# A change to a kernel

A Trainium2 kernel in raw Bass. Each change is traced through the code before it is run; then its result is given, and at the end why.

## The inputs

The reference program's inputs, by name, type and shape:

~~~text
x: float32 [8, 256, 256]
ctx_2048: float32 [8, 77, 512]
mask_BxS2_ik0: int32 [8, 77]
g_xattn: float32 [2]
g_ffn: float32 [2]
L0_xattn_b: float32 [1]
L0_ffn_gate_w: float32 [64, 256]
L0_ffn_gate_bias: float32 [64]
L0_ffn_Wg: float32 [64, 176, 256]
L0_ffn_Wu: float32 [64, 176, 256]
L0_ffn_Wd: float32 [64, 256, 176]
L0_ffn_Sg: float32 [352, 256]
L0_ffn_Su: float32 [352, 256]
L0_ffn_Sd: float32 [256, 352]
L1_xattn_w_qkv: float32 [768, 256]
L1_xattn_w_proj: float32 [256, 256]
L1_xattn_b_proj: float32 [256]
L1_ffn_norm_w: float32 [256]
L1_ffn_w1: float32 [1024, 256]
L1_ffn_w3: float32 [1024, 256]
L1_ffn_w2: float32 [256, 1024]
L1_ffn_gate_w: float32 [8, 256]
L1_ffn_a1: float32 [8, 16, 256]
L1_ffn_b1: float32 [8, 1024, 16]
L1_ffn_a3: float32 [8, 16, 256]
L1_ffn_b3: float32 [8, 1024, 16]
L1_ffn_a2: float32 [8, 16, 1024]
L1_ffn_b2: float32 [8, 256, 16]
~~~

## The kernel

This version passes the check below. Parts that the changes do not touch are left out, as marked.

~~~python
from contextlib import ExitStack
import concourse.bass as bass
from concourse import mybir
F32 = mybir.dt.float32
F32R = mybir.dt.float32r
BF16 = mybir.dt.bfloat16
FP16 = mybir.dt.float16
I32 = mybir.dt.int32
ALU = mybir.AluOpType
ACT = mybir.ActivationFunctionType
AX = mybir.AxisListType.X
P = 128
BATCH, SEQ, D = 8, 256, 256
T = BATCH * SEQ
NT = T // P
TB = SEQ // P
DC = D // P
NKEY = 77
LN_EPS, RMS_EPS = 1e-5, 1e-6
NEG, FAR = -1e30, 3e38
H0, DH0 = 8, 32
# ... lines 22 to 33 left out
E0, I0, TOPK = 64, 176, 8
# ... lines 35 to 41 left out
NBLK = T * TOPK // P + E0
# ... lines 43 to 45 left out
YB = TOPK
# ... lines 47 to 55 left out
XG = 4
XS, YS = 8, 4
AHEAD_G = 5
class Chain:
# ... lines 60 to 63 left out
    def step(self, ins):
        ins.then_inc(self.sem, 1)
        self.k += 1
    def wait(self):
        self.eng.wait_ge(self.sem, self.base + self.k)
    def link(self, ins):
        self.step(ins)
        self.wait()
def after(eng, sem, count):
    if not (isinstance(count, int) and count <= 0):
        eng.wait_ge(sem, count)
def bass_flamingo(nc, A, out):
    with ExitStack() as ctx:
# ... lines 77 to 88 left out
        mv = sb("mv", [P, NT, 2])
# ... lines 90 to 93 left out
        rstd = sb("rstd", [P, NT])
# ... lines 95 to 105 left out
        slotG = sb("slotG", [P, NT * TOPK], I32)
# ... lines 107 to 110 left out
        veD = sb("veD", [P, 2, TB])
        r0D = sb("r0D", [P, 2, TB])
        r1D = sb("r1D", [P, 2, TB])
        rstdD = sb("rstdD", [P, 2, TB])
        done_row = sb("done_row", [1, E0], I32)
        free0 = nc.sbuf_bytes_remaining
        with ExitStack() as region:
# ... lines 118 to 133 left out
            top8 = s("top8", [P, NT, TOPK])
# ... lines 135 to 145 left out
            kv = s("kv", [P, NT, TOPK])
            slotI = s("slotI", [P, NT * TOPK], I32)
            blkI = s("blkI", [P, NT * TOPK], I32)
            blkH = s("blkH", [P, NT * TOPK, 2], FP16)
            parH = s("parH", [P, NT * TOPK, 2], FP16)
# ... lines 151 to 154 left out
            ohP = s("ohP", [P, OHS, TOPK, P], FP16)
            ohB = s("ohB", [P, OHS, TOPK, NBLK], FP16)
# ... lines 157 to 214 left out
        with ExitStack() as region:
            s = tensors(region)
            kA = s("kA", [P, BATCH * DC, HC0 * NKEY])
            vA = s("vA", [NKEY, BATCH, H0, DH0 + 1])
# ... lines 219 to 226 left out
            oA = s("oA", [P, H0, DH0])
# ... lines 228 to 261 left out
        ld_x = [sem(f"ld_x{g}") for g in range(XG)]
# ... lines 263 to 266 left out
        ve_ready, pow_ready = sem("ve_ready"), sem("pow_ready")
# ... lines 268 to 286 left out
        k_ld = [sem(f"k_ld{r}") for r in range(4)]
        k_red, k_used = sem("k_red"), sem("k_used")
        k_half = sem("k_half")
        HALF_ROWS = TOPK // 2
        def landed(b, r):
            return 16 * TOPK * (b // 2 + 1) - (16 * HALF_ROWS if b % 2 == 0 and r == 1 else 0)
# ... lines 293 to 321 left out
        def blocks(eng, body, extra=1, load=None):
            def one_pass(first, i, steps):
                if load:
                    load(first)
                for n in range(steps):
                    body(first + n, i, n)
# ... lines 328 to 333 left out
        def table(eng, row, first, n, low, high):
            _, values = nc.values_load_multi_w_load_instructions(
                row[0:1, bass.ds(first, n)], engines=[eng.engine], min_val=low, max_val=high,
                skip_runtime_bounds_check_because="the tables are clamped to these bounds when they are made")
            return values
        EARLY_B, LATE_B = slice(0, NT - 4), slice(NT - 4, NT)
        EARLY_E, LATE_E = slice(0, NT - 2 * TB), slice(NT - 2 * TB, NT)
        def inside(j):
            return not isinstance(j, int) or 0 <= j < NRUN
# ... lines 343 to 353 left out
        def values_at(b, r, rows, chunks):
            return v1[rows, r, chunks, :, 0:4:3, :]
        def unit_bank(b, j):
            n = len(FIRST_BANKS) if isinstance(b, int) and b == 0 else 1
            return FIRST_BANKS[j % n], j - n
        def unit_needs(j):
            return -1 if j < U_K else U_K - 1 if j < U_ROWS else U_Q if rows_of(j)[0] else U_K
        VALUES_AFTER = 2
        SCORE_BANKS = (0, 1, 7)
        def score_bank(k):
            return SCORE_BANKS[k % AHEAD]
        def last_in_bank(k):
            return k - AHEAD if k >= AHEAD else max(n for n in range(STEPS) if n % AHEAD == k) - STEPS
        def rows_of(j):
            is_q = 1 - (j - U_ROWS) % 2
            return 1 - is_q if j >= UNITS - 2 else is_q, 2 * ((j - U_ROWS) // 2)
        REC_AT, COPY_AT, DEN_AT, ATT_AT = 0, 3, 5, 6
        REDUCE_AT, SUMS_AT, VE_AT, RSTD_AT = (9, 11, 14, 16), (13, 18), 20, 28
        FIRST_REDUCE_AT, FIRST_SUMS_AT, FIRST_VE_AT = (11, 13, 16, 18), (15, 20), 22
        SECOND_REDUCE_AT, SECOND_SUMS_AT, SECOND_VE_AT, SECOND_RSTD_AT, SECOND_NORM_AT = (0, 1, 2, 3), (4, 4), 5, 8, 9
        PROJ_AT, RES_AT = ((6, 7), (9, 10)), (8, 11)
        E_VE_AT, E_POW_AT, E_RSTD_AT, E_NORM_AT = 12, 14, 18, (19, 20)
        E_TURN_AT, E_COPY_AT, E_LOGITS_AT, E_TAKE_AT = (23, 25), (24, 26), 27, 28
        ZERO_PIECES = 6
        E_SUMS = 1
        SELECT_AT = (1, 3, 4, 5, 6, 7, 9, 10, 12, 13, 14)
        HEAD_HIGH_AT, HEAD_HALF_AT, HEAD_TURN_AT, HEAD_RANKS_AT, HEAD_LOW_AT, HEAD_COPY_AT = 4, 19, 21, 23, 25, 27
        HEAD_BANK = 2
        E_VE, E_POW, E_NORMED, E_LOGITS, E_TAKEN, E_STEPS = 1, 2, (3, 4), 9, 10, 10
        SEL_LESS, SEL_EXP, SEL_DONE, SEL_STEPS = 1, 2, 3, 3
        def e_turned(b, r):
            return E_STEPS * b + (6 if last_batch(b) else 5 + 2 * r)
        def e_copied(b, r):
            return E_STEPS * b + (7 + r if last_batch(b) else 6 + 2 * r)
        LATE_TURN_AT, LATE_LOGITS_AT, LATE_EXP_AT = 1, 2, 5
        LATE_SELECT_AT = {4: (0,), 5: (1, 2, 3), 6: (4, 5, 6), 7: (7, 8, 9, 10)}
        def at_step(b, k):
            b, k = (b - 1, k + STEPS) if k < 0 else (b + 1, k - STEPS) if k >= STEPS else (b, k)
            return None if isinstance(b, int) and not 0 <= b < BATCH else (b, k)
# ... lines 393 to 395 left out
        def unit_at(b):
            return FIRST_UNIT_AT if isinstance(b, int) and b == 0 else UNIT_AT
        def to_come(b):
            return not isinstance(b, int) or b < BATCH
        def last_batch(b):
            return isinstance(b, int) and b + 1 == BATCH
# ... lines 402 to 411 left out
        def chunk_back(b, f, back):
            if f >= back:
                return b, f - back
            return None if isinstance(b, int) and b == 0 else (b - 1, f - back + FC1)
# ... lines 416 to 421 left out
        def _(sp):
            xv = A["x"].rearrange("(t p) d -> p t d", p=P)
            tiles = NT // XG
            sp.dma_start(x[:, 0:tiles, :], xv[:, 0:tiles, :]).then_inc(ld_x[0], 16)
# ... lines 426 to 429 left out
            sp.dma_start(x[:, tiles:2 * tiles, :], xv[:, tiles:2 * tiles, :]).then_inc(ld_x[1], 16)
            sp.wait_ge(a_zero, 1)
            for h in range(HC0):
                sp.dma_start(kA[h * DH0:(h + 1) * DH0, :, h * NKEY:(h + 1) * NKEY],
                             A["kA"][h].rearrange("d (n k) -> d n k", k=NKEY)).then_inc(ld_k, 16)
            for b in range(BATCH):
                sp.dma_start(vA[:, b, :, 0:DH0], A["ctx"][b][:, D:2 * D].rearrange("k (h d) -> k h d", h=H0)).then_inc(ld_a, 16)
            for g in range(2, XG):
                sp.dma_start(x[:, g * tiles:(g + 1) * tiles, :], xv[:, g * tiles:(g + 1) * tiles, :]).then_inc(ld_x[g], 16)
# ... lines 439 to 446 left out
            for g in range(XG):
# ... lines 448 to 521 left out
            for b in range(BATCH):
                if b == BATCH - 2:
                    sp.wait_ge(k_red, 2 * NT)
# ... lines 525 to 550 left out
        def _(pool):
# ... lines 552 to 555 left out
            own.step(pool.memset(vA[:, :, :, DH0:DH0 + 1], 1.0))
# ... lines 557 to 560 left out
                                        pattern=[[-1, P]], channel_multiplier=1))
            own.step(pool.affine_select(out=triu[:], in_=triu[:], compare_op=ALU.is_gt, fill=0.0, base=0,
                                        pattern=[[1, P]], channel_multiplier=-1))
            own.step(pool.affine_select(out=tri8[:], in_=tri8[:], compare_op=ALU.is_gt, fill=0.0, base=0,
                                        pattern=[[1, NG], [-1, NG]], channel_multiplier=0))
            own.step(pool.iota(iotaP[:], [[1, P]], base=0, channel_multiplier=0, allow_small_or_imprecise_dtypes=True))
            own.step(pool.iota(iotaB[:], [[1, NBLK]], base=0, channel_multiplier=0, allow_small_or_imprecise_dtypes=True))
            own.step(pool.iota(id1[:], [[P, NT]], base=1, channel_multiplier=1, allow_small_or_imprecise_dtypes=True))
            own.step(pool.iota(padv[:], [[1, 1]], base=T + 1, channel_multiplier=1, allow_small_or_imprecise_dtypes=True))
            own.step(pool.iota(blkno[:], [[P, 2]], base=0, channel_multiplier=1, allow_small_or_imprecise_dtypes=True))
            own.wait()
            pool.memset(r0[:], 0.0).then_inc(const_ready, 1)
            def power(phase, tiles):
                pool.wait_ge(ve_ready, phase + 1)
                pool.tensor_tensor(r0[:, tiles], ve[:, tiles], half[:, tiles], ALU.pow).then_inc(pow_ready, 1)
            pool.wait_ge(const_ready, 2)
            power(0, slice(0, NT // XG))
            power(1, slice(NT // XG, NT))
            power(2, EARLY_B)
            power(3, LATE_B)
            def shared_h(t, r, i):
                for f in range(2):
                    pool.wait_ge(s_silu, 2 * t + f + 1)
                    pool.wait_ge(s_u, 2 * t + f + 1)
                    after(pool, s_th, t)
                    pool.tensor_tensor(hC[:, f, :], sg[:, f, :], us[:, f, :], ALU.mult).then_inc(s_h, 1)
            def s_sum(t, r):
                pool.wait_ge(s_y, t + 1)
                pool.wait_ge(b_n, NT)
                rows = x[:, bass.ds(t, 1), :].rearrange("p t d -> p (t d)")
                pool.tensor_tensor(rows, rows, yC[:, r, :], ALU.add).then_inc(s_add, 1)
            def s_step(t, r, i):
                shared_h(t, r, i)
                if not (isinstance(t, int) and t == 0):
                    s_sum(t - 1, 1 - r)
            s_step(0, 0, 0)
            s_step(1, 1, 0)
# ... lines 598 to 614 left out
            pool.wait_ge(b_st, 16 * XG)
# ... lines 616 to 632 left out
            def gather_row(b, s, r, k):
                u = TOPK * (TB * b + r) + k
                q = TB * s + r
                pool.indirect_dma_start(out=yg[:, q, k, :], out_offset=None, in_=y_rows,
                                        in_offset=bass.IndirectOffsetOnAxis(ap=slotG[:, u:u + 1], axis=0)).then_inc(k_half if (b, r) == (0, 1) and k < HALF_ROWS else k_ld[q], 16)
            def gather_y(b, s, tiles=range(TB)):
                for r in tiles:
                    if b >= 2:
                        pool.wait_ge(k_red, 2 * (TB * (b - 2) + r + 1))
                    for k in range(TOPK):
                        gather_row(b, s, r, k)
            def gather_in_turn(b, n, step):
                r, k = n // TOPK, n % TOPK
                if k == 0:
                    pool.wait_ge(k_red, 2 * (TB * (b - 2) + r + 1))
# ... lines 648 to 657 left out
            def power_d(phase, s):
                pool.wait_ge(ve_ready, phase + 1)
                pool.tensor_tensor(r0D[:, s, :], veD[:, s, :], half[:, 0:2 * TB].rearrange("p (s t) -> p s t", s=2)[:, s, :], ALU.pow).then_inc(pow_ready, 1)
# ... lines 661 to 676 left out
            def e_power(b):
                pool.wait_ge(e_in, E_STEPS * b + E_VE)
                tiles = slice(TB * b, TB * (b + 1))
                pool.tensor_tensor(r0[:, tiles], ve[:, tiles], half[:, tiles], ALU.pow).then_inc(e_in, 1)
            def context(b, r):
                pool.wait_ge(d_ctx, 16 * b + 16)
                if not (isinstance(b, int) and b < 2):
# ... lines 684 to 701 left out
            GATHER_STEP = STEPS // (TB * TOPK)
            SUM_AFTER = (6, 10)
            def sum_rows(b, r):
                t, q = TB * b + r, TB * (b % 2) + r
                pool.wait_ge(k_ld[q], landed(b, r))
                pool.wait_ge(k_red, 2 * t)
# ... lines 708 to 710 left out
                after(pool, k_used, t - 2 * TB + 1)
                pool.tensor_tensor(ysum[:, q, :], yg[:, q, 0, :], yg[:, q, 1, :], ALU.add).then_inc(k_red, 2)
            def long_work(b, quarter):
                if b == BATCH - 3:
                    split(2 + quarter)
                if b == BATCH - 2 and quarter < 3:
                    split(6 + 2 * quarter)
                    split(7 + 2 * quarter)
                if last_batch(b) and quarter == 0:
                    f_rest_nT(0)
                    f_masks(0)
                if last_batch(b) and quarter == 2:
                    f_rest_lT(0)
            def pool_batch(b, s, i):
                if b == 0:
                    pool.wait_ge(k_red, 2 * TB)
                    for k in range(FIRST_GATHERS):
                        gather_row(2, 0, 0, k)
                    power_d(5, slice(1, 2))
                    for k in range(FIRST_GATHERS, TOPK):
                        gather_row(2, 0, 0, k)
                    for k in range(TOPK):
                        gather_row(2, 0, 1, k)
                if to_come(b + 1):
                    add_bias(b + 1)
                if b == 0:
                    spread_rec(0, 0)
                for n in range(TB * TOPK):
                    at = GATHER_STEP * n
                    if to_come(b + 3):
                        gather_in_turn(b + 3, n, STEPS * b + at)
                    if at in SUM_AFTER and b and to_come(b + 2):
                        sum_rows(b + 2, SUM_AFTER.index(at))
                    if at == (FIRST_VE_AT if b == 0 else VE_AT) and to_come(b + 2):
                        power_d(b + 6, slice(s, s + 1))
                    if at == E_POW_AT and b:
                        e_power(b - 1)
                    if (at + GATHER_STEP) % (TB * HG1) == 0:
                        g = at // (TB * HG1)
                        if b or g:
                            spread_rec(b, g)
                    if (n + 1) % 4 == 0:
                        long_work(b, n // 4)
                if to_come(b + 2):
                    context(b + 2, s)
                if b == BATCH - 2:
                    own.link(pool.memset(triE[:], 1.0))
                    pool.affine_select(out=triE[:], in_=triE[:], compare_op=ALU.is_gt, fill=0.0, base=0,
                                       pattern=[[1, E1], [-1, E1]], channel_multiplier=0).then_inc(const_ready, 1)
            def f_masks(b):
                pool.wait_ge(e_sel, SEL_DONE + SEL_STEPS * (TB * b >= EARLY_E.stop))
                after(pool, f_low, LOW_STEPS * b)
                tiles = slice(TB * b, TB * (b + 1))
                for kind in range(3):
                    pool.tensor_copy(maskS[:, kind, :, :].rearrange("p t (e r) -> p t e r", e=E1),
                                     selE[:, kind, tiles, :].unsqueeze(3).broadcast_to([P, TB, E1, R1]))
                pool.tensor_copy(maskS[:, 3, :, :], rho[:, tiles].unsqueeze(2).broadcast_to([P, TB, ER])).then_inc(f_low, 1)
            def f_rest_nT(b):
                pool.wait_ge(f_nT, NT_STEPS * b + NT_HIGH)
                after(pool, f_h, FC1 * (b - 1))
                pool.tensor_tensor(nTE[1][:, b % 2, :, :], nA[:, b % 2, :, :], nTE[0][:, b % 2, :, :].bitcast(F32), ALU.subtract).then_inc(f_nT, 1)
            def f_rest_lT(b):
                pool.wait_ge(f_low, LOW_STEPS * b + LOW_HIGH)
                after(pool, f_d, FC1 * (b - 1))
                pool.tensor_tensor(lT[1][:, b % 2, :, :, :], lF, lT[0][:, b % 2, :, :, :].bitcast(F32), ALU.subtract).then_inc(f_low, 1)
            power_d(4, slice(0, 1))
            for n in range(FIRST_GATHERS, NORM_GATHERS):
                gather_row(1, 1, *divmod(n, TOPK))
            pool.wait_ge(d_n, TB)
            split(0)
            split(1)
            pool.wait_ge(ld_d, 64)
            context(0, 0)
            for n in range(NORM_GATHERS, TB * TOPK):
                gather_row(1, 1, *divmod(n, TOPK))
            pool.wait_ge(d_gate, 1)
            add_bias(0)
            context(1, 1)
            for b in range(BATCH):
                pool_batch(b, b % 2, b // 2)
            e_power(BATCH - 1)
            for b in range(1, BATCH):
                f_rest_nT(b)
                f_masks(b)
                f_rest_lT(b)
        @block.scalar
        def _(act):
# ... lines 798 to 813 left out
            def a_step(t, r, i):
                a_copy_pT(t)
                if not (isinstance(t, int) and t + 3 >= NT):
                    a_copy_nT(t + 3, 1 - r)
                if not (isinstance(t, int) and t + 2 >= NT):
# ... lines 819 to 847 left out
            def s_step(t, r, i, tiles=()):
                first = isinstance(t, int) and t == 0
                for f in range(2):
# ... lines 851 to 856 left out
                    if f == 0 and not first:
# ... lines 858 to 860 left out
                if not first:
# ... lines 862 to 885 left out
            def c_step(j, i, n):
# ... lines 887 to 891 left out
                if inside(j - 1):
                    if isinstance(j, int) and j == 1:
# ... lines 894 to 896 left out
                    if not (isinstance(j, int) and j <= YS):
# ... lines 898 to 908 left out
            def d_unit(b, r, j):
# ... lines 910 to 919 left out
                elif j == U_Q:
                    i = act.activation(kqh[:, 1, :, :], two, ACT.Copy, scale=float(DH1) ** -0.5)
                else:
                    m, p = rows_of(j)
                    if m:
                        for h in range(2):
                            rows = slice(h * (P // 2), (h + 1) * (P // 2))
# ... lines 927 to 964 left out
            def e_exp(tiles, phase):
                act.wait_ge(e_sel, SEL_STEPS * phase + SEL_LESS)
# ... lines 967 to 1013 left out
            def f_batch(b, r, i):
                for f in range(FC1):
                    if f == LATE_EXP_AT and isinstance(b, int) and b == 0:
# ... lines 1017 to 1031 left out
        def _(pe):
# ... lines 1033 to 1040 left out
            def keep_busy(bank, n):
                for _ in range(n):
                    mm(ps[:, bank, 0:2 * P], ident[:], two_idents, True, True)
# ... lines 1044 to 1053 left out
            def a_step(t, r, i):
# ... lines 1055 to 1059 left out
                if not (isinstance(t, int) and t + 2 >= NT):
                    a_scores(t + 2, r, i + 1)
                else:
                    keep_busy(1 + 2 * r, 5)
                if not (isinstance(t, int) and t + 3 >= NT):
                    a_transpose(t + 3, 1 - r)
                after(pe, a_od, t)
                n = DH0 + 1
# ... lines 1068 to 1080 left out
            keep_busy(4, 10)
# ... lines 1082 to 1091 left out
            for t in range(NT):
# ... lines 1093 to 1099 left out
                if t % 2:
                    keep_busy(4, 1)
# ... lines 1102 to 1126 left out
            def s_step(t, r, i):
                first = isinstance(t, int) and t == 0
                for f in range(2):
# ... lines 1130 to 1134 left out
                    if f == 0 and not first:
                        s_transpose_h(t - 1)
                if not first:
# ... lines 1138 to 1168 left out
            def onehots(t, r):
                pe.wait_ge(b_oh, 2 * t + 2)
                pe.wait_ge(b_ohn, t + 1)
                for k in range(TOPK):
                    last = mm(ps[:, POS[1], 0:NBLK], ohP[:, r, k, :], ohB[:, r, k, :], t == 0 and k == 0, t == NT - 1 and k == TOPK - 1)
# ... lines 1174 to 1246 left out
            def d_unit(b, j, parts=(0, 1)):
# ... lines 1248 to 1267 left out
                else:
                    m, p0 = rows_of(j)
                    if isinstance(b, int) and b == 0:
# ... lines 1271 to 1288 left out
            def d_transpose(b, k):
                pe.wait_ge(d_exp, STEPS * b + k + 1)
                after(pe, d_eva if k % 2 else d_evd, H1 * b + k // 2)
                for c, at in enumerate(KEYS_AT):
                    last = pe.transpose(ps[:, 5 + k % 2, c * P:(c + 1) * P], pD[:, k % AHEAD, at:at + P], ident[:])
                last.then_inc(d_pt, 1)
# ... lines 1295 to 1310 left out
            def d_sums(b, g):
                pe.wait_ge(d_rx, NG1 * b + g + 1)
                after(pe, d_att, NG1 * b + g)
                if g == E_SUMS and not (isinstance(b, int) and b == 0):
# ... lines 1315 to 1358 left out
            def f_ranks(b, r, bank):
                pe.wait_ge(f_low, LOW_STEPS * b + LOW_COPIED)
                for m in range(2):
                    for c in range(DC):
                        last = mm(ps[:, bank, m * SEQ:(m + 1) * SEQ], ga13[:, c, E1 + m * ER:E1 + (m + 1) * ER],
                                  nA[:, r, c, :], c == 0, c == DC - 1)
                last.then_inc(f_low, 1)
            def split_products(o, stationary, moving, start, stop, **kw):
                for n, (a, b) in enumerate(((0, 0), (0, 1), (1, 0))):
                    last = mm(o, stationary[a], moving[b], start and n == 0, stop and n == 2, **kw)
                return last
            def f_base(b, r, f, m):
                for c in range(DC):
                    split_products(ps[:, f % 4, m * SEQ:(m + 1) * SEQ], [w[:, m, c, f * P:(f + 1) * P] for w in w13],
                                   [n[:, r, c, :] for n in nTE], m == 0 and c == 0, False, skip_group_check=True)
            def d_batch(b, s, i):
                for k in range(STEPS):
                    if n := at_step(b, k + AHEAD):
                        d_scores(*n, s if k + AHEAD < STEPS else 1 - s)
                    d_transpose(b, k)
                    n = at_step(b, k - VALUES_AFTER)
                    if n and (n[1] + 1) % (TB * HPV) == 0:
                        d_values(n[0], n[1] // TB + 1 - HPV, s if k >= VALUES_AFTER else 1 - s, i)
                    if n := group_end(b, k, DEN_AT):
                        d_sums(*n)
                    for t in range(TB):
                        if k in PROJ_AT[t] and not (isinstance(b, int) and b == 0):
                            d_project(b - 1, t, PROJ_AT[t].index(k))
                    for j, steps in enumerate(unit_at(b)):
                        if k in steps and not last_batch(b):
                            d_unit(b + 1, j, (steps.index(k),) if len(steps) > 1 else (0, 1))
                    if not (isinstance(b, int) and b == 0):
                        if k in E_TURN_AT:
                            e_turn(b - 1, E_TURN_AT.index(k))
                        if k == E_LOGITS_AT:
                            e_logits(b - 1, 3, D)
                    if last_batch(b):
                        f_head(k)
            pe.wait_ge(d_zero, ZERO_PIECES + 1)
            for j in range(UNITS):
                d_unit(0, j)
            for k in range(AHEAD):
                d_scores(0, k, 0)
            batches(pe, d_batch)
            d_values(BATCH - 1, H1 - HPV, 1, 0)
            FIRST_BASES = 3
            def first_base(f):
                for m in range(2):
                    f_base(0, 0, f, m)
            pe.wait_ge(r_done, 12)
            pe.wait_ge(f_nT, NT_LOW)
            pe.wait_ge(d_exp, TB * H1 * BATCH)
            first_base(0)
            d_sums(BATCH - 1, NG1 - 1)
            first_base(1)
# ... lines 1414 to 1428 left out
            def f_masks(b):
                if isinstance(b, int) and b == 1:
# ... lines 1431 to 1450 left out
            def f_free(b, f):
                if f == 0:
                    pe.wait_ge(f_nT, NT_STEPS * b + NT_LOW)
                if f == 3 and isinstance(b, int) and b == 0:
# ... lines 1455 to 1479 left out
            def f_batch(b, r, i):
                for f in range(FC1):
                    f_first(b, r, f, not (isinstance(b, int) and b == 0 and f < FIRST_BASES))
                    if f == OUT_AT and not (isinstance(b, int) and b == 0):
# ... lines 1484 to 1488 left out
                    if isinstance(b, int) and b == 0:
# ... lines 1490 to 1503 left out
        def _(dve):
            own, sub, norms = Chain(dve, dve_own), Chain(dve, dve_sub), Chain(dve, dve_norms)
# ... lines 1506 to 1513 left out
            def newton(powers, phase, r0, r1, ve, dst, scale, chain):
                dve.wait_ge(powers, phase + 1)
                chain.link(dve.tensor_tensor(r1, r0, r0, ALU.mult))
                chain.link(dve.tensor_tensor(r1, r1, ve, ALU.mult))
                chain.link(dve.tensor_scalar(r1, r1, -0.5 * scale, 1.5 * scale, ALU.mult, ALU.add))
                chain.link(dve.tensor_tensor(dst, r0, r1, ALU.mult))
            def variances(tiles):
                for t in range(tiles.start, tiles.stop):
                    norms.step(dve.bn_aggr(mv[:, t, :], stats[:, t, :]))
                norms.wait()
            def rsqrt_in(tiles, src, eps):
                dve.tensor_scalar(ve[:, tiles], src, eps, None, ALU.add).then_inc(ve_ready, 1)
            def rsqrt_out(phase, tiles, dst, scale):
                newton(pow_ready, phase, r0[:, tiles], r1[:, tiles], ve[:, tiles], dst, scale, norms)
            def norm(t, r, scale):
                return dve.tensor_scalar(nS[:, r, None, :], x[:, bass.ds(t, 1), :], mv[:, bass.ds(t, 1), 0:1].rearrange("p t o -> p (t o)"),
                                         col(scale, t), ALU.subtract, ALU.mult)
            def tile_stats(t):
                return dve.bn_stats(stats[:, bass.ds(t, 1), :].rearrange("p t o -> p (t o)"),
                                    x[:, bass.ds(t, 1), :].rearrange("p t d -> p (t d)"))
            dve.memset(kA[:], 0.0).then_inc(a_zero, 1)
            dve.wait_ge(ld_small, 64)
            own.link(dve.tensor_scalar(bias0[:].rearrange("p b k -> p (b k)"), maskI[:], -1.0, -NEG, ALU.add, ALU.mult))
            own.link(dve.tensor_scalar(bias0[:], bias0[:], bvec[:, 0:1], None, ALU.add))
            end()
            def first_stats(g0, g1, phase):
                tiles = slice(g0 * NT // XG, g1 * NT // XG)
                for g in range(g0, g1):
                    dve.wait_ge(ld_x[g], 16)
                    for t in range(g * NT // XG, (g + 1) * NT // XG):
                        own.step(tile_stats(t))
                own.wait()
                variances(tiles)
                rsqrt_in(tiles, mv[:, tiles, 1], LN_EPS)
                rsqrt_out(phase, tiles, rstd[:, tiles], float(DH0) ** -0.5)
                end()
            first_stats(0, 1, 0)
            dve.wait_ge(tanh_ready, 1)
            def a_norm(t, r):
                after(dve, a_t, t - 1)
                norm(t, r, rstd).then_inc(a_n, 1)
            def a_less_max(t, r, b):
                dve.wait_ge(a_s, t + 1)
                after(dve, a_exp, t - 1)
                sub.at(2 * t)
                sub.link(dve.tensor_tensor(sA[:, r, :, :].rearrange("p (c h) k -> p c h k", c=DC),
                                           ps[:, 1 + 2 * r:3 + 2 * r, 0:HC0 * NKEY].rearrange("p c (h k) -> p c h k", h=HC0),
                                           bias0[:, bass.ds(b, 1), :].unsqueeze(2).broadcast_to([P, DC, HC0, NKEY]), ALU.add))
                sub.link(dve.tensor_reduce(mxA[:, r, :], sA[:, r, :, :], AX, ALU.max))
                dve.tensor_tensor(sA[:, r, :, :], sA[:, r, :, :], mxA[:, r, :].unsqueeze(2).broadcast_to([P, H0, NKEY]),
                                  ALU.subtract).then_inc(a_sub, 1)
            def a_step(t, r, i):
                if not (isinstance(t, int) and t + 2 >= NT):
                    a_less_max(t + 2, r, i + 1)
                first = isinstance(t, int) and t == 0
                own.at(total[0] if first else total[0] + 3 * t - 1)
                own.wait()
                dve.wait_ge(a_o, t + 1)
                o = ps[:, 7, 0:H0 * (DH0 + 1)].rearrange("p (h n) -> p h n", h=H0)
                own.step(dve.reciprocal(recA[:], o[:, :, DH0]))
                sums_ready = own.base + own.k
                if not first:
                    own.step(tile_stats(t - 1))
                dve.wait_ge(dve_own, sums_ready)
                dve.tensor_tensor(oA[:], o[:, :, 0:DH0], recA[:].unsqueeze(2).broadcast_to([P, H0, DH0]), ALU.mult).then_inc(a_od, 1)
                if not (isinstance(t, int) and t + 4 >= NT):
                    a_norm(t + 4, r)
                dve.wait_ge(a_od, t + 1)
                if isinstance(t, int) and t == NT - 2:
                    variances(EARLY_B)
                    rsqrt_in(EARLY_B, mv[:, EARLY_B, 1], LN_EPS)
                own.step(dve.scalar_tensor_tensor(out=x[:, bass.ds(t, 1), :], in0=oA[:].rearrange("p h d -> p (h d)").unsqueeze(1),
                                                  scalar=tg[:, 0:1], in1=x[:, bass.ds(t, 1), :], op0=ALU.mult, op1=ALU.add))
            for t in range(4):
                a_norm(t, t % 2)
            a_less_max(0, 0, 0)
            a_less_max(1, 1, 0)
            first_stats(1, XG, 1)
            pairs(dve, a_step, ahead=4)
            total[0] += 3 * NT - 1
            begin()
            own.wait()
            own.step(tile_stats(NT - 1))
            own.wait()
            variances(LATE_B)
            rsqrt_in(LATE_B, mv[:, LATE_B, 1], LN_EPS)
            rsqrt_out(2, EARLY_B, rstd[:, EARLY_B], 1.0)
            end()
            for t in range(NT):
                if t == 2:
                    rsqrt_out(3, LATE_B, rstd[:, LATE_B], 1.0)
                dve.tensor_scalar(nB[:, t, :], x[:, t, :], mv[:, t, 0:1], rstd[:, t:t + 1], ALU.subtract, ALU.mult).then_inc(b_n, 1)
            begin()
            dve.wait_ge(ld_b, 32)
            dve.wait_ge(const_ready, 2)
            def ranks(vals, nt, n, gt, eq, tri, rk, chain=own):
                other = vals.unsqueeze(2).broadcast_to([P, nt, n, n])
                this = vals.unsqueeze(3).broadcast_to([P, nt, n, n])
                g4, e4 = (a.rearrange("p (t i) j -> p t i j", t=nt) for a in (gt, eq))
                chain.step(dve.tensor_tensor(g4, other, this, ALU.is_gt))
                chain.link(dve.tensor_tensor(e4, other, this, ALU.is_equal))
                e3 = eq.rearrange("p (t i) j -> p t (i j)", t=nt)
                chain.link(dve.tensor_tensor(e3, e3, tri[:].rearrange("p i j -> p (i j)").unsqueeze(1).broadcast_to([P, nt, n * n]), ALU.mult))
                chain.link(dve.tensor_tensor(gt, gt, eq, ALU.add))
                chain.link(dve.tensor_reduce(rk, gt, AX, ALU.add))
            def choose(tiles):
                nt = tiles.stop - tiles.start
                groups = slice(tiles.start * NG, tiles.stop * NG)
# ... lines 1622 to 1642 left out
                own.link(dve.tensor_scalar(rank_, rank_, float(TOPG), None, ALU.is_lt))
# ... lines 1644 to 1648 left out
                own.wait()
                for t in range(nt):
                    own.step(dve.match_replace(rep_[:, t, :], top8[:, tiles.start + t, :], masked[:, t, :], FAR))
                own.wait()
# ... lines 1653 to 1662 left out
            for half_of in (slice(0, NT // 2), slice(NT // 2, NT)):
# ... lines 1664 to 1668 left out
            own.link(dve.tensor_scalar(nbI[:], ps[:, 7, 0:E0], 1.0, float(P - 1), ALU.max, ALU.add))
# ... lines 1670 to 1679 left out
            own.step(dve.tensor_scalar(done_row[:], cum[0:1, PAD:], float(NT), None, ALU.add))
# ... lines 1681 to 1684 left out
            own.link(dve.tensor_scalar(off[:], off[:], float(P), None, ALU.mult))
# ... lines 1686 to 1689 left out
            own.wait()
# ... lines 1691 to 1693 left out
            own.wait()
            dve.wait_ge(b_pos, 2)
            blk_slot = slot_row[:]
            own.link(dve.tensor_scalar(blk_slot, ps[0:1, 7, P:P + NBLK], float(E0 - 1), None, ALU.min))
# ... lines 1698 to 1707 left out
            own.step(dve.tensor_copy(parH[:], slotI[:].unsqueeze(2).broadcast_to([P, NT * TOPK, 2])))
            own.link(dve.tensor_copy(blkH[:], blkI[:].unsqueeze(2).broadcast_to([P, NT * TOPK, 2])))
            end()
            def rows_of_a_tile(out, iota, number, t, n):
                twos = [P, TOPK, n // 2, 2]
                return dve.tensor_tensor(out.rearrange("p k (n a) -> p k n a", a=2),
                                         iota[:].rearrange("p (n a) -> p n a", a=2).unsqueeze(1).broadcast_to(twos),
                                         number[:, bass.ds(TOPK * t, TOPK), :].unsqueeze(2).broadcast_to(twos), ALU.is_equal)
# ... lines 1716 to 1732 left out
            def c_step(j, i, n):
# ... lines 1734 to 1740 left out
                after(dve, c_dn, max(NT, NT + j - 1) if isinstance(j, int) else NT + j - 1)
                dve.tensor_copy(hT[:, n % 2, :, :], ps[0:IC, 4 + n % 2, 0:2 * P].rearrange("p (c n) -> p c n", c=2)).then_inc(c_hT, 1)
                if isinstance(j, int) and 2 <= j < 2 + ZERO_PIECES:
# ... lines 1744 to 1755 left out
            def e_ve_in(b):
                tiles = slice(TB * b, TB * (b + 1))
                dve.wait_ge(dve_own, total[0] + TB * (b + 1))
                variances(tiles)
                norms.link(dve.tensor_scalar(rr[:, tiles], mv[:, tiles, 1], 1.0 + RMS_EPS, None, ALU.mult))
                dve.tensor_scalar(ve[:, tiles], rr[:, tiles], LN_EPS * RMS_EPS, None, ALU.add).then_inc(e_in, 1)
            def e_rstd(b):
                tiles = slice(TB * b, TB * (b + 1))
                newton(e_in, E_STEPS * b + E_POW - 1, r0[:, tiles], r1[:, tiles], ve[:, tiles], rr[:, tiles], 1.0, norms)
# ... lines 1765 to 1777 left out
            def select(tiles, phase, gt, eq, part):
                nt = tiles.stop - tiles.start
                flat = slice(tiles.start * E1, tiles.stop * E1)
                lg_, pr_, m1_, s1_, rk_, rho_ = lg[:, tiles, :], pr[:, tiles, :], m1E[:, tiles], s1E[:, tiles], rkE[:, flat], rho[:, tiles]
                first, second, less = (selE[:, j, tiles, :] for j in range(3))
# ... lines 1783 to 1785 left out
                if part == 0:
                    dve.wait_ge(e_in, E_STEPS * (tiles.stop // TB))
                    norms.link(dve.tensor_reduce(m1_, lg_, AX, ALU.max))
                    dve.tensor_tensor(pr_, lg_, of_tile(m1_), ALU.subtract).then_inc(e_sel, 1)
                if part == 1:
                    dve.wait_ge(e_sel, SEL_STEPS * phase + SEL_EXP)
                    norms.link(dve.tensor_reduce(s1_, pr_, AX, ALU.add))
                    norms.link(dve.reciprocal(s1_, s1_))
                    norms.link(dve.tensor_tensor(pr_, pr_, of_tile(s1_), ALU.mult))
# ... lines 1795 to 1797 left out
                if part == 2:
                    norms.link(dve.tensor_tensor(gt_.rearrange("p (t i) j -> p t i j", t=nt), other, this, ALU.is_gt))
                if part == 3:
                    norms.link(dve.tensor_tensor(eq_.rearrange("p (t i) j -> p t i j", t=nt), other, this, ALU.is_equal))
                if part == 4:
                    dve.wait_ge(const_ready, 4)
                    e3 = eq_.rearrange("p (t i) j -> p t (i j)", t=nt)
                    norms.link(dve.tensor_tensor(e3, e3, triE[:].rearrange("p i j -> p (i j)").unsqueeze(1).broadcast_to([P, nt, E1 * E1]), ALU.mult))
                if part == 5:
                    norms.link(dve.tensor_tensor(gt_, gt_, eq_, ALU.add))
                if part == 6:
                    norms.link(dve.tensor_reduce(rk_, gt_, AX, ALU.add))
                if part in (7, 8):
                    sel_, w_ = ((first, w0), (second, w1))[part - 7]
                    norms.link(dve.tensor_scalar(sel_, rk_.rearrange("p (t e) -> p t e", t=nt), float(part - 7), None, ALU.is_equal))
                    norms.link(dve.tensor_tensor(lg_, pr_, sel_, ALU.mult))
                    norms.link(dve.tensor_reduce(w_, lg_, AX, ALU.add))
                if part == 9:
                    norms.step(dve.tensor_tensor(s1_, w0, w1, ALU.add))
                    norms.link(dve.reciprocal(rho_, w0))
                    norms.step(dve.tensor_tensor(rho_, rho_, w1, ALU.mult))
                    norms.link(dve.reciprocal(s1_, s1_))
                if part == 10:
                    norms.step(dve.tensor_tensor(less, second, first, ALU.subtract))
                    norms.link(dve.tensor_tensor(w0, w0, s1_, ALU.mult))
                    norms.step(dve.tensor_tensor(second, second, of_tile(rho_), ALU.mult))
                    norms.link(dve.tensor_scalar(w0, w0, tg[:, 3:4], None, ALU.mult))
# ... lines 1825 to 1827 left out
            def d_reduce(b, s, r, part):
                t, q = TB * b + r, TB * s + r
                if part == 0:
                    dve.wait_ge(k_ld[q], landed(b, r))
                    after(dve, k_used, t - 2 * TB + 1)
                cols = slice(part * D // 2, (part + 1) * D // 2)
                dve.tensor_reduce(ysum[:, q, cols], yg[:, q, :, cols].rearrange("p k d -> p d k"), AX, ALU.add).then_inc(k_red, 1)
            def d_sum(b, s, r):
                t = TB * b + r
                sub.at(sum_step(b) + r)
                dve.wait_ge(k_red, 2 * t + 2)
                dve.scalar_tensor_tensor(out=x[:, bass.ds(t, 1), :], in0=ysum[:, TB * s + r, None, :], scalar=tg[:, 2:3],
                                         in1=x[:, bass.ds(t, 1), :], op0=ALU.mult, op1=ALU.add).then_inc(k_used, 1)
                dve.wait_ge(k_used, t + 1)
                sub.step(dve.bn_stats(stD[:, s, r, :], x[:, bass.ds(t, 1), :].rearrange("p t d -> p (t d)")))
            def d_ve(b, s):
                sub.at(sum_step(b) + TB)
                sub.wait()
                for r in range(TB):
                    sub.step(dve.bn_aggr(mvD[:, s, r, :], stD[:, s, r, :]))
                sub.wait()
                dve.tensor_scalar(veD[:, s, :], mvD[:, s, :, 1], LN_EPS, None, ALU.add).then_inc(ve_ready, 1)
            def d_rstd(b, s):
                sub.at(sum_step(b) + 2 * TB)
                newton(pow_ready, b + 4, r0D[:, s, :], r1D[:, s, :], veD[:, s, :], rstdD[:, s, :], 1.0, sub)
            def d_norm(b, s):
                for r in range(TB):
                    after(dve, d_p, UNITS * (b - 1) + 1)
                    after(dve, e_in, E_STEPS * (b - 2))
                    dve.tensor_scalar(nS[:, r, None, :], x[:, bass.ds(TB * b + r, 1), :], mvD[:, s, r, 0:1],
                                      rstdD[:, s, r:r + 1], ALU.subtract, ALU.mult).then_inc(d_n, 1)
            def d_rest(b, j):
                dve.wait_ge(d_ea, UNITS * b + j + 1)
                m = int(j == U_Q)
                dve.scalar_tensor_tensor(out=kql[:, m, :, :], in0=ps[:, unit_bank(b, j)[0], :].rearrange("p (c n) -> p c n", c=DC),
                                         scalar=float(DH1) ** -0.5 if m else 1.0, in1=kqh[:, m, :, :].bitcast(F32),
                                         op0=ALU.mult, op1=ALU.subtract).then_inc(d_el, 1)
            def d_max(b, k):
                dve.wait_ge(d_s, STEPS * b + k + 1)
                dve.tensor_reduce(nmx[:, k:k + 1], ps[:, score_bank(k), 0:NK1], AX, ALU.max, negate=True).then_inc(d_mx, 1)
            def d_copy_pT(b, k):
                h, t = k // TB, k % TB
# ... lines 1870 to 1881 left out
            def d_residual(b, r):
# ... lines 1883 to 1889 left out
                own.step(tile_stats(t))
# ... lines 1891 to 1918 left out
            def d_batch(b, r, i):
                for k in range(STEPS):
# ... lines 1921 to 1932 left out
                    if to_come(b + 2):
                        reduce_at, sums_at, ve_at = (FIRST_REDUCE_AT, FIRST_SUMS_AT, FIRST_VE_AT) if b == 0 else (REDUCE_AT, SUMS_AT, VE_AT)
# ... lines 1935 to 1940 left out
                        if k == RSTD_AT:
                            d_rstd(b + 2, r)
                    for t in range(TB):
                        if k == RES_AT[t] and not (isinstance(b, int) and b == 0):
# ... lines 1945 to 1963 left out
            def first_halves():
                begin()
                for h, arrived, rows in ((0, k_half, ysum[:, 1, :]), (1, k_ld[1], yg[:, 1, 0, :])):
                    dve.wait_ge(arrived, 16 * HALF_ROWS)
                    own.link(dve.tensor_reduce(rows, yg[:, 1, h * HALF_ROWS:(h + 1) * HALF_ROWS, :].rearrange("p k d -> p d k"), AX, ALU.add))
                dve.tensor_tensor(ysum[:, 1, :], ysum[:, 1, :], yg[:, 1, 0, :], ALU.add).then_inc(k_red, 2)
# ... lines 1970 to 2027 left out
            def f_batch(b, r, i):
                for f in range(FC1):
                    if isinstance(b, int) and b == 0:
# ... lines 2031 to 2037 left out
                    if f == OUT_AT and not (isinstance(b, int) and b == 0):
# ... lines 2039 to 2042 left out
                    if f == OUT_AT and not (isinstance(b, int) and b == 0):
# ... lines 2044 to 2054 left out
def kernel(**inputs):
# ... lines 2056 to 2088 left out
    arrays = {
        "x": g["x"].reshape(T, D),
        "ctx": ctx,
        "kA": ctx[:, :, 0:D].reshape(BATCH, NKEY, DC, HC0, DH0).transpose(3, 4, 0, 2, 1).reshape(HC0, DH0, -1),
# ... lines 2093 to 2116 left out
~~~

## The check

Each version is built for the chip and then run in the instruction-level simulator with its race detector on. The run must end, and the outputs must be finite and agree with the reference within bounds. A version can fail by a data race, a semaphore race, a deadlock, NaN or inf, wrong values, a read of memory that it has not written, or a refusal by the build. The simulator fills memory that was never written with NaN and refuses most reads of bytes that still belong to an earlier tile.

## Change 1, to the kernel above

~~~diff
--- before.py
+++ after.py
@@ -1394,6 +1394,20 @@
                             e_logits(b - 1, 3, D)
                     if last_batch(b):
                         f_head(k)
+            keep_busy(0, 12)
+            for n in range(TOPK):
+                pe.wait_ge(k_ld[0], 16 * (n + 1))
+                keep_busy(0, 4)
+            for n in range(HALF_ROWS):
+                pe.wait_ge(k_half, 16 * (n + 1))
+                keep_busy(0, 4)
+            for n in range(HALF_ROWS):
+                pe.wait_ge(k_ld[1], 16 * (n + 1))
+                keep_busy(0, 4)
+            pe.wait_ge(k_red, 2 * TB)
+            keep_busy(0, 4)
+            pe.wait_ge(k_used, TB)
+            keep_busy(0, 3)
             pe.wait_ge(d_zero, ZERO_PIECES + 1)
             for j in range(UNITS):
                 d_unit(0, j)
~~~

### Trace

1. The diff has one hunk, on the PE queue, between the definition of `d_batch` and `pe.wait_ge(d_zero, ZERO_PIECES + 1)`.
 - `keep_busy(0, 12)`: twelve matmuls into PSUM bank 0, columns 0 to 255.
 - Eight trips: a wait on `k_ld[0]` at 16, 32, ..., 128, each followed by four matmuls into bank 0.
 - Four trips: a wait on `k_half` at 16, 32, 48, 64, four matmuls each.
 - Four trips: a wait on `k_ld[1]` at 16, 32, 48, 64, four matmuls each.
 - A wait on `k_red` at 2 * TB = 4, then four matmuls.
 - A wait on `k_used` at TB = 2, then three matmuls.
 No new buffer, name or shape appears.

2. Operands of the new matmuls. `keep_busy` issues `mm(ps[:, bank, 0:2 * P], ident[:], two_idents, True, True)`. The output is 256 fp32 columns, 1 KiB, inside one 2 KiB bank. `ident` and `two_idents` are already read by `keep_busy(4, 10)` earlier in the PE program, so their bytes are written much earlier. The operands are legal and written.

3. Does a dummy matmul spoil a sum that lives in bank 0? Each starts and stops its own group, which clears the written-bits of bank 0 and overwrites 256 columns. The following PE work is `d_unit(0, j)` and `d_scores(0, k, 0)`, with `SCORE_BANKS = (0, 1, 7)`. These come later on the same queue, and the Trainium skill states in its PSUM page that matmuls start and complete in program order, so their writes land after the dummies. A batch-0 score in bank 0 is therefore not overwritten by these dummies.

4. Can an earlier reader still be in bank 0? The phase before is the expert phase. Its printed use is banks `4 + n % 2` in `hT`'s copy; the lines that name its other banks and its last evacuations are left out. The first `keep_busy(0, 12)` stands before the `d_zero` wait and before any new wait, so nothing in the hunk covers such a reader. The deciding lines are left out; this stays possible and unproven.

5. Who increments `k_ld[0]`? In `gather_row`: `.then_inc(k_half if (b, r) == (0, 1) and k < HALF_ROWS else k_ld[q], 16)`, with q = TB * s + r. For b = 0, s = 0, r = 0, q is 0, and `gather_y` runs `for k in range(TOPK): gather_row(b, s, r, k)` with no wait between trips for b < 2. So eight indirect DMAs, each adding 16, are in flight together on the one semaphore. The call for b = 0 is in a left-out part, but the function body has no wait for it inside the k loop.

6. What did the earlier code wait for on it? `landed(0, 0)` = 16 * 8 * 1 = 128, the sum of all eight. `landed(0, 1)` = 128 - 64 = 64, the sum of the four later rows of tile 1, and `first_halves` waits for 16 * HALF_ROWS = 64 on both `k_half` and `k_ld[1]`. Every one of these is the full total of what has been issued at that point. The half wait even has its own semaphore, `k_half`, so that the first four rows can be told from the last four.

7. The new waits, by hand. First trip: `pe.wait_ge(k_ld[0], 16)` with up to eight DMAs outstanding. Which increments meet it? The Trainium skill, on DMA, states that each participating engine posts its own +1 as it finishes, that engines finish independently, and that when two DMAs in flight share a semaphore a smaller threshold can pass through a mixture of their increments. So 16 can be ten from row 0 and six from row 1, or all of row 1. Middle trip, n = 3: 64 can be met by any mixture of eight rows. Last trip, n = 7: 128 is the total, and that wait alone is determinate. On `k_half`, 16, 32 and 48 are partial, 64 is total; on `k_ld[1]`, the same.

8. Does some order close this? All gathers leave from the Pool queue, yet one queue gives no completion order, by the same page; and the Pool code puts no wait on `k_ld` between gathers of one batch-0 tile. Does it matter that nothing reads `yg` behind these waits? The values are not at risk, since the matmuls touch only `ident` and bank 0. The check, however, counts a wait that different increments can meet as a fault in itself. Thirteen waits of that form are added: seven on `k_ld[0]`, three on each of the others.

9. `k_red` at 4 and `k_used` at 2. `d_reduce` adds 1 in each of two parts, or `first_halves` adds 2; tiles 0 and 1 give 4. The Pool already waits for `2 * TB` on it before issuing batch 2's second gathers. `sum_rows` from Pool adds to it only after `pool.wait_ge(k_red, 2 * t)`, so tile order is kept. `k_used` gets one from each `d_sum` on DVE, in order. These are determinate.

10. Can PE hang? The increments come from Pool gathers and DVE sums of batch 0. Printed `d_reduce` and `d_sum` wait only on `k_ld`, `k_used` and `k_red`, none of them fed by PE. Pool's gathers for tile (1, 1) come before its `d_gate` wait. Every threshold is within the totals of 128, 64, 64, 4 and 2. No cycle is visible.

11. Weighing. The partial waits on shared DMA semaphores are present on every schedule and stand in printed lines; the bank 0 reader is only possible. The forecast is a semaphore race at the first `pe.wait_ge(k_ld[0], 16)`, with the remaining doubt being whether the detector treats gathers from one queue as ordered.

Verdict before the run: it fails with a semaphore race (chance of passing: 17 in 100).

### Result

The version failed with a semaphore race.

~~~text
SemaphoreRace: PE (I-17830) waits for semaphore $189 k_ld0 >= 16, which can be met by Pool (I-3796) (incremented it to 16) and also by Pool (I-3817) (incremented it to 128): on hardware the wait may pass after either.
~~~

## Trying a fix

Step 7 found this: `k_ld0 >= 16` can be met by any of the eight Pool gathers, I-3796 to I-3817, and the `k_half` and `k_ld[1]` loops share the slip. Each wait must ask for its whole batch: 128, 64, 64. All dummy matmuls stay.

~~~diff
--- before.py
+++ after.py
@@ -1396,12 +1396,12 @@
                         f_head(k)
             keep_busy(0, 12)
+            pe.wait_ge(k_ld[0], 16 * TOPK)
             for n in range(TOPK):
-                pe.wait_ge(k_ld[0], 16 * (n + 1))
                 keep_busy(0, 4)
+            pe.wait_ge(k_half, 16 * HALF_ROWS)
             for n in range(HALF_ROWS):
-                pe.wait_ge(k_half, 16 * (n + 1))
                 keep_busy(0, 4)
+            pe.wait_ge(k_ld[1], 16 * HALF_ROWS)
             for n in range(HALF_ROWS):
-                pe.wait_ge(k_ld[1], 16 * (n + 1))
                 keep_busy(0, 4)
             pe.wait_ge(k_red, 2 * TB)
~~~

Each of the three waits now needs every increment issued for batch 0. Batch 2's gathers onto the same semaphores follow the `k_red` waits, hence follow the counted increments. The totals match those that `landed` and `first_halves` already use. Two doubts remain from left-out lines: an earlier reader of bank 0 still unfinished at `keep_busy(0, 12)`, and a DVE wait on PE placed before `d_sum`. Both seem less likely than a pass. Chance of passing: 77 in 100.

The patched version passed the check.

The pass confirms that waiting for 128, 64 and 64 cures the fault; the patched version was not run on a chip. No dummy matmul is lost, but the pacing by single rows is given up: the dummies of each group's loop now start only after all its rows have arrived. "Each wait must ask for its whole batch" is too strong: one semaphore per row would also do. The message names only `k_ld0`; that the loops on `k_half` and `k_ld[1]` race too is read from the code.

## Why change 1 failed

The deciding rule comes from the Trainium skill on DMA: DMAs in flight that share a semaphore finish independently, so a partial count can mix their increments. Among such DMAs, an increment that a wait does not count is safe only when it is ordered after the wait or after the increments counted. Before the change, `landed` and `first_halves` asked for full totals.

On a chip the wait really can pass early, but behind it stand only dummy matmuls from `ident` into bank 0, so by the code this race alone corrupts no value; the checker objects.

The trace in hindsight. Steps 5 to 8 decided it, and the count of thirteen partial waits (7 + 3 + 3) holds. Step 5 rested on a left-out call for b = 0, which the message supports.

Step 9 is too narrow where it says "before issuing batch 2's second gathers": in `pool_batch` the wait at `2 * TB` stands before all 16 gathers of batch 2, the first ones included. The finding does not rest on it.

The first result settles step 11's doubt: these gathers are not taken as ordered by leaving from one queue. The patched version keeps `keep_busy(0, 12)` and passes, so the check met no conflict from step 4's possible reader of bank 0; the lines that would show what guards it are left out. Its run also ended, which agrees with step 10.

To carry over. When a change adds waits on a DMA semaphore that several DMAs raise, check for each threshold that every increment it does not count is ordered after the wait or after the increments it counts; among DMAs in flight together, only their full total tells which have landed.
